# A change to a kernel

A Trainium2 kernel in Tile for eight cores. Each change is traced through the code before it is run; then its result is given, and at the end why.

## The inputs

From the reference program:

~~~python
kernel_name = 'mk_recurrent_d1_jaxref_r2_9564ea'
_drawn_inputs = setup_float32
def setup_float32(seed: int=0):
    np.random.seed(seed)
    _w = jnp.asarray
    def _L0_attn_setup():
        import jax, jax.numpy as jnp
        import numpy as np
        D_MODEL = 1024
        N_HEADS = 16
        HEAD_DIM = D_MODEL // N_HEADS
        SCALE = HEAD_DIM ** (-0.5)
        key = jax.random.key(0)
        ks = jax.random.split(key, 9)
        B, L, D = (4, 2048, D_MODEL)
        s = 1.0 / np.sqrt(D)
        inp = {'x': jax.random.normal(ks[0], (B, L, D), dtype=jnp.float32)}
        inp['Wq'] = jax.random.normal(ks[1], (D, D), dtype=jnp.float32) * s
        inp['bq'] = jnp.zeros((D,), dtype=jnp.float32)
        inp['Wk'] = jax.random.normal(ks[2], (D, D), dtype=jnp.float32) * s
        inp['bk'] = jnp.zeros((D,), dtype=jnp.float32)
        inp['Wv'] = jax.random.normal(ks[3], (D, D), dtype=jnp.float32) * s
        inp['bv'] = jnp.zeros((D,), dtype=jnp.float32)
        inp['Wo'] = jax.random.normal(ks[4], (D, D), dtype=jnp.float32) * s
        inp['bo'] = jnp.zeros((D,), dtype=jnp.float32)
        return inp
    _L0_attn_in = _L0_attn_setup()
    def _L0_ffn_setup():
        import jax, jax.numpy as jnp
        import numpy as np
        E = 8
        K = 2
        CAP = 256
        H = 1024
        F = 4096
        key = jax.random.key(0)
        ks = jax.random.split(key, 6)
        inp = {'hidden_states': jax.random.normal(ks[0], (2, 512, H), jnp.float32), 'router_w': jax.random.normal(ks[1], (E, H), jnp.float32) * (0.01 / np.sqrt(H)), 'w1': jax.random.normal(ks[2], (F, H), jnp.float32) * (1.0 / np.sqrt(H)), 'b1': jax.random.normal(ks[3], (F,), jnp.float32) * 0.01, 'w2': jax.random.normal(ks[4], (H, F), jnp.float32) * (1.0 / np.sqrt(F)), 'b2': jax.random.normal(ks[5], (H,), jnp.float32) * 0.01}
        return inp
    _L0_ffn_in = _L0_ffn_setup()
    _d = {'L0_attn_x': _L0_attn_in['x'], 'L0_attn_Wq': _L0_attn_in['Wq'], 'L0_attn_bq': _L0_attn_in['bq'], 'L0_attn_Wk': _L0_attn_in['Wk'], 'L0_attn_bk': _L0_attn_in['bk'], 'L0_attn_Wv': _L0_attn_in['Wv'], 'L0_attn_bv': _L0_attn_in['bv'], 'L0_attn_Wo': _L0_attn_in['Wo'], 'L0_attn_bo': _L0_attn_in['bo'], 'L0_ffn_router_w': _L0_ffn_in['router_w'], 'L0_ffn_w1': _L0_ffn_in['w1'], 'L0_ffn_b1': _L0_ffn_in['b1'], 'L0_ffn_w2': _L0_ffn_in['w2'], 'L0_ffn_b2': _L0_ffn_in['b2']}
    _x0 = _d['L0_attn_x']
    _d['L0_attn_x'] = jax.random.normal(jax.random.fold_in(jax.random.key(0), 1), (4, 1024, 1024), dtype=_x0.dtype)
    del _x0
    return _d
def setup_float32(seed=0):
    import zlib
    import numpy as np
    out = dict(_drawn_inputs(seed))
    spreads = {'L0_attn_bq': (0.0, 0.432),
     'L0_attn_bk': (0.0, 0.333),
     'L0_attn_bv': (0.0, 0.1),
     'L0_attn_bo': (0.0, 2.0)}
    factors = {'L0_ffn_b1': 8.0, 'L0_ffn_b2': 8.0}
    for name, (base, spread) in spreads.items():
        noise = np.random.default_rng([zlib.crc32(name.encode()), seed]).standard_normal(out[name].shape)
        drawn = base * np.exp(spread * noise) if base else spread * noise
        out[name] = jnp.asarray(drawn.astype(out[name].dtype))
    for name, factor in factors.items():
        out[name] = (out[name] * factor).astype(out[name].dtype)
    return out
def setup_inputs():
    return {k: jnp.asarray(v).astype(jnp.bfloat16) for k, v in setup_float32(0).items()}
~~~

## The kernel

This version passes the check below.

~~~python
import contextlib
import concourse.bass as bass
from concourse import mybir
from concourse.masks import make_identity, make_upper_triangular
ACT = mybir.ActivationFunctionType
ALU = mybir.AluOpType
AX = mybir.AxisListType
BF = mybir.dt.bfloat16
F32 = mybir.dt.float32
U32 = mybir.dt.uint32
I32 = mybir.dt.int32
ALL8 = ("core_a", "core_b", "hbm")
LOW4 = ("core_b", "hbm")
GROUPS = [list(range(8))]
NB = 4
D = 1024
CAP = 256.0
NT = 32
NU = 8
NG = 2
H = 512
W = 256
def input_shard_spec():
    return {
        "L0_attn_Wq": (ALL8, None),
        "L0_attn_Wk": (ALL8, None),
        "L0_attn_Wv": (ALL8, None),
        "L0_attn_Wo": (LOW4, None),
        "L0_attn_bq": (ALL8,),
        "L0_attn_bk": (ALL8,),
        "L0_attn_bv": (ALL8,),
        "L0_attn_bo": (LOW4,),
        "L0_ffn_w1": (ALL8, None),
        "L0_ffn_b1": (ALL8,),
        "L0_ffn_w2": (None, ALL8),
        "L0_ffn_b2": (LOW4,),
    }
def kernel(tc, ins, outs):
    nc = tc.nc
    out = outs[0]
    x = ins["L0_attn_x"]
    xrows = x[:, :, :].rearrange("b l d -> (b l) d")
    xquar = x[:, :, :].rearrange("b l (c d) -> (b l c) d", d=W)
    orows = out[:, :, :].rearrange("b l d -> (b l) d")
    pid_s = nc.sync.partition_id()
    kvd = nc.dram_tensor("kvd", [NB * D, 128], BF)
    TT = nc.vector.tensor_tensor
    TS = nc.vector.tensor_scalar
    STT = nc.vector.scalar_tensor_tensor
    COPY = nc.vector.tensor_copy
    MM = nc.tensor.matmul
    def after(inst, dep):
        tc.add_manual_dep(inst.ins, dep.ins.name, mybir.DependencyInfo(
            mybir.DependencyClass.Sync, mybir.DependencyReason.DATA), reason="pace")
        return inst
    with (
        tc.sbuf_pool(name="const", bufs=1) as cp,
        tc.sbuf_pool(name="big", bufs=1) as bp,
        tc.sbuf_pool(name="work", bufs=2) as wp,
        tc.psum_pool(name="ps", bufs=2) as pp,
        contextlib.ExitStack() as early,
        contextlib.ExitStack() as late,
        tc.manual_schedule(engines={mybir.EngineType.PE, mybir.EngineType.DVE,
                                    mybir.EngineType.Activation, mybir.EngineType.Pool}),
    ):
        ep = early.enter_context(tc.sbuf_pool(name="early", bufs=1))
        pid_v = nc.vector.partition_id()
        rwn = ep.tile([8, D], BF, name="rwn")
        nc.scalar.dma_start(out=rwn[:], in_=ins["L0_ffn_router_w"][:, :])
        wnat = {n: ep.tile([128, D], BF, name="n_" + n) for n in ("Wk", "Wv", "Wq")}
        nc.scalar.dma_start(out=wnat["Wk"][:], in_=ins["L0_attn_Wk"][:, :])
        xs = ep.tile([128, NB, D], BF, name="xs")
        for b in range(NB):
            nc.sync.dma_start(out=xs[:, b, :], in_=x[b, bass.ds(pid_s * 128, 128), :])
        nc.sync.dma_start(out=wnat["Wv"][:], in_=ins["L0_attn_Wv"][:, :])
        bias_b = cp.tile([128, 7], BF, name="bias_b")
        for i, n in enumerate(("bq", "bk", "bv")):
            nc.sync.dma_start(out=bias_b[:, i:i + 1], in_=ins["L0_attn_" + n][:].rearrange("(p o) -> p o", o=1))
        nc.sync.dma_start(
            out=bias_b[:, 3:7], in_=ins["L0_ffn_b1"][:].rearrange("(t p) -> p t", p=128),
            allow_slow_non_contiguous=True)
        w1n = ep.tile([128, 4, D], BF, name="w1n")
        w2n = ep.tile([128, 8, 512], BF, name="w2n")
        won = ep.tile([128, 2, D], BF, name="won")
        bob = cp.tile([128, W], BF, name="bob")
        b2b = cp.tile([128, W], BF, name="b2b")
        ident = cp.tile([128, 128], BF, name="ident")
        make_identity(nc, ident[:])
        ones = cp.tile([128, 128], BF, name="ones")
        nc.vector.memset(ones[:], 1.0)
        triu = ep.tile([128, 128], BF, name="triu")
        make_upper_triangular(nc, triu[:])
        trim = ep.tile([128, 128], BF, name="trim")
        nc.gpsimd.tensor_tensor(out=trim[:], in0=triu[:], in1=ones[:], op=ALU.subtract)
        iota = ep.tile([128, 128], BF, name="iota")
        nc.gpsimd.iota(iota[:], [[1, 128]], base=0, channel_multiplier=0, allow_small_or_imprecise_dtypes=True)
        iota8 = cp.tile([128, 8], F32, name="iota8")
        nc.gpsimd.iota(iota8[:], [[1, 8]], base=0, channel_multiplier=0, allow_small_or_imprecise_dtypes=True)
        iotp = cp.tile([128, 1], F32, name="iotp")
        nc.gpsimd.iota(iotp[:], [[0, 1]], base=0, channel_multiplier=1, allow_small_or_imprecise_dtypes=True)
        iott = ep.tile([128, NT], F32, name="iott")
        nc.gpsimd.iota(iott[:], [[1, NT]], base=0, channel_multiplier=0, allow_small_or_imprecise_dtypes=True)
        iotL = ep.tile([128, 4, 16], BF, name="iotL")
        nc.gpsimd.iota(iotL[:], [[0, 4], [1, 16]], base=1, channel_multiplier=0, allow_small_or_imprecise_dtypes=True)
        iotc = cp.tile([128, 4], F32, name="iotc")
        nc.gpsimd.iota(iotc[:], [[1, 4]], base=0, channel_multiplier=0, allow_small_or_imprecise_dtypes=True)
        mhalf = cp.tile([128, 1], F32, name="mhalf")
        nc.vector.memset(mhalf[:], -0.5)
        onesf = cp.tile([128, H], BF, name="onesf")
        nc.vector.memset(onesf[:], 1.0)
        segm = ep.tile([128, 16, NT], BF, name="segm")
        nc.gpsimd.memset(segm[:], 1.0)
        nc.gpsimd.memset(segm[:, :, 0:1], 0.0)
        def blocks(ap, n=8):
            return [ap[:, k * 128:(k + 1) * 128] for k in range(n)]
        def evac(dst, src, eng):
            if eng == "A":
                return nc.scalar.copy(dst, src)
            if eng == "V":
                return COPY(out=dst, in_=src)
            n = dst.shape[1] // 2
            nc.scalar.copy(dst[:, :n], src[:, :n])
            return COPY(out=dst[:, n:], in_=src[:, n:])
        def transposed(srcs):
            ps = pp.tile([128, 8, 128], BF, name="tps", bufs=2)
            for j, s in enumerate(srcs):
                nc.tensor.transpose(ps[:, j, :], s, ident[:])
            return ps
        def transpose8(dst, srcs, eng):
            return evac(dst, transposed(srcs)[:], eng)
        fillers = []
        def fill(n=1):
            for _ in range(min(n, len(fillers))):
                fillers.pop(0)()
        def ln_part(xt, h, st6=None):
            if st6 is None:
                st6 = wp.tile([128, 2, 6], F32, name="st6")
            nc.vector.bn_stats(out=st6[:, h, :], in_=xt[:, h * 512:(h + 1) * 512])
            return st6
        def ln_stats(xt, stat, rstd, st6=None):
            if st6 is None:
                st6 = ln_part(xt, 0)
            ln_part(xt, 1, st6)
            nc.vector.bn_aggr(out=stat, in_=st6[:])
            TS(out=rstd, in0=stat[:, 1:2], scalar1=1e-5, scalar2=None, op0=ALU.add)
        def ln_rstd(rstd):
            nc.gpsimd.tensor_tensor(out=rstd, in0=rstd, in1=mhalf[:], op=ALU.pow)
        def ln_apply(xt, stat, rstd):
            xn = wp.tile([128, D], BF, name="xn")
            TS(out=xn[:], in0=xt, scalar1=stat[:, 0:1], scalar2=rstd, op0=ALU.subtract, op1=ALU.mult)
            return xn
        def exchange(dst, src, stream, **kw):
            with tc.collective(replica_groups=GROUPS, shared_outs=[dst], shared_ins=[],
                               sems=1, stream=stream) as cc:
                (recv,) = cc.sems
                inc = cc.remote_dma_broadcast_einops(dst, src, remote_sem=recv, **kw)
                return cc.wait_inc(recv, inc, acquire=[dst], acquire_for_writing=[])
        wT = {}
        def make_wT(n, eng):
            wT[n] = cp.tile([128, 8, 128], BF, name="T_" + n)
            return transpose8(wT[n][:], blocks(wnat[n]), eng)
        stat = ep.tile([128, NB, 2], F32, name="stat")
        rstd = ep.tile([128, NB], F32, name="rstd")
        lps = pp.tile([128, NB + 1, 8], F32, name="sm", bufs=1)
        rT = {}
        xnb = {}
        xT = {}
        def raw_T(b, eng):
            rT[b] = ep.tile([128, 8, 128], BF, name="rT", bufs=2)
            transpose8(rT[b][:], blocks(xs[:, b, :]), eng)
        def logits(b):
            for k in range(8):
                MM(lps[:, b, :], lhsT=rT[b][:, k, :], rhs=rwT[:, k, :], start=(k == 0), stop=(k == 7))
        def normalize(b):
            xnb[b] = ln_apply(xs[:, b, :], stat[:, b, :], rstd[:, b:b + 1])
        def xn_T(xn, eng):
            xo = wp.tile([128, 8, 128], BF, name="xo", bufs=4)
            return xo, transpose8(xo[:], blocks(xn), eng)
        def send_x(b, xo):
            xT[b] = bp.tile([128, 8, 8, 128], BF, name=f"xT{b}", tag="xT", bufs=4)
            exchange(xT[b][:], xo[:], "x", repeat="R p k t -> S p R k t")
        def own_stats(b, st6=None):
            ln_stats(xs[:, b, :], stat[:, b, :], rstd[:, b:b + 1], st6)
        own_stats(0)
        ln_rstd(rstd[:, 0:1])
        part = ln_part(xs[:, 1, :], 0)
        rwT = ep.tile([128, 8, 8], BF, name="rwT")
        rps = pp.tile([128, 8, 8], BF, name="tps", bufs=2)
        for k in range(8):
            nc.tensor.transpose(rps[:, k, :], rwn[:, k * 128:(k + 1) * 128], ident[:8, :8])
        nc.scalar.copy(rwT[:], rps[:])
        raw_T(0, "A")
        for k in range(8):
            MM(lps[:, NB, :], lhsT=ones[:], rhs=rwT[:, k, :], start=(k == 0), stop=(k == 7))
        raw_T(1, "A")
        normalize(0)
        own_stats(1, part)
        xo, _ = xn_T(xnb[0], "V")
        send_x(0, xo)
        logits(0)
        ln_rstd(rstd[:, 1:2])
        own_stats(2)
        raw_T(2, "A")
        logits(1)
        ln_rstd(rstd[:, 2:3])
        own_stats(3)
        raw_T(3, "A")
        logits(2)
        ln_rstd(rstd[:, 3:4])
        normalize(1)
        logits(3)
        lraw = ep.tile([128, NB + 1, 8], F32, name="lraw")
        COPY(out=lraw[:], in_=lps[:])
        lg = ep.tile([128, NB, 8], F32, name="lg")
        top = ep.tile([128, NB, 8], F32, name="top")
        idx = ep.tile([128, NB, 8], U32, name="idx")
        pay = ep.tile([128, NB, 4], F32, name="pay")
        ex4 = ep.tile([128, NB, 8], F32, name="ex4")
        se = ep.tile([128, NB], F32, name="se")
        TT(out=lg[:], in0=lraw[:, NB:NB + 1, :].to_broadcast([128, NB, 8]),
           in1=stat[:, :, 0:1].to_broadcast([128, NB, 8]), op=ALU.mult)
        TT(out=lg[:], in0=lraw[:, 0:NB, :], in1=lg[:], op=ALU.subtract)
        TT(out=lg[:], in0=lg[:], in1=rstd[:].unsqueeze(2).to_broadcast([128, NB, 8]), op=ALU.mult)
        for b in range(NB):
            nc.vector.max(out=top[:, b, :], in_=lg[:, b, :])
        TT(out=ex4[:], in0=top[:], in1=top[:, :, 0:1].to_broadcast([128, NB, 8]), op=ALU.subtract)
        nc.scalar.activation(ex4[:], ex4[:], ACT.Exp)
        xo, _ = xn_T(xnb[1], "A")
        make_wT("Wk", "A")
        make_wT("Wv", "A")
        for b in range(NB):
            nc.vector.max_index(out=idx[:, b, :], in_max=top[:, b, :], in_values=lg[:, b, :])
        COPY(out=pay[:, :, 0:2], in_=idx[:, :, 0:2])
        nc.vector.tensor_reduce(out=se[:], in_=ex4[:], axis=AX.X, op=ALU.add)
        nc.vector.reciprocal(out=se[:], in_=se[:])
        TT(out=pay[:, :, 2:4], in0=ex4[:, :, 0:2], in1=se[:].unsqueeze(2).to_broadcast([128, NB, 2]), op=ALU.mult)
        pall = ep.tile([128, 8, NB, 4], F32, name="pall")
        exchange(pall[:], pay[:], "r", repeat="R p b v -> S p R b v")
        def mine(ap):
            return ap.rearrange("p (b r) -> p b r", r=8)[:, :, bass.ds(pid_v, 1)]
        vals = ep.tile([128, NB, 7], BF, name="vals")
        COPY(out=vals[:, :, 0:1], in_=iotp[:].unsqueeze(1).to_broadcast([128, NB, 1]))
        TS(out=vals[:, :, 1:2], in0=mine(iott[:]), scalar1=1.0, scalar2=None, op0=ALU.add)
        COPY(out=vals[:, :, 3:4], in_=stat[:, :, 0:1])
        COPY(out=vals[:, :, 5:6], in_=rstd[:].unsqueeze(2))
        TT(out=vals[:, :, 4:5], in0=stat[:, :, 0:1], in1=vals[:, :, 3:4], op=ALU.subtract)
        TT(out=vals[:, :, 6:7], in0=rstd[:].unsqueeze(2), in1=vals[:, :, 5:6], op=ALU.subtract)
        send_x(1, xo)
        bias = cp.tile([128, 7], F32, name="bias")
        COPY(out=bias[:], in_=bias_b[:])
        carry = cp.tile([128, NB], F32, name="carry")
        phk = {}
        kvs = {}
        def proj(w, xt, half):
            ps = pp.tile([128, 512], F32, name="mm", bufs=3)
            for k in range(8):
                MM(ps[:], lhsT=wT[w][:, k, :], rhs=xt[:, half * 4:half * 4 + 4, k, :],
                   start=(k == 0), stop=(k == 7))
            return ps
        def phi_act(ps, col):
            ex = wp.tile([128, 512], BF, name="phe")
            nc.scalar.activation(ex[:], ps[:], ACT.Exp, bias=bias[:, col:col + 1])
            re = wp.tile([128, 512], BF, name="phr")
            act = nc.scalar.activation(re[:], ps[:], ACT.Relu, bias=bias[:, col:col + 1])
            return ex, re, act
        def phi_sum(ex, re, tag="ph"):
            ph = wp.tile([128, 512], BF, name=tag)
            STT(out=ph[:], in0=ex[:], scalar=1.0, in1=re[:], op0=ALU.min, op1=ALU.add)
            return ph
        psk = {}
        def k_proj(b, half):
            psk[b, half] = phi_act(proj("Wk", xT[b], half), 1)
            return psk[b, half][2]
        def k_phi(b, half):
            phk[b, half] = phi_sum(*psk[b, half][:2])
        def k_half(b, half):
            k_proj(b, half)
            k_phi(b, half)
        def v_half(b, half):
            v_proj(b, half)
            v_sum(b, half)
        psv = {}
        def v_proj(b, half):
            psv[b, half] = proj("Wv", xT[b], half)
        def v_sum(b, half, between=None):
            kv = ep.tile([128, H], F32, name="kv", bufs=2)
            STT(out=kv[:], in0=psv[b, half][:], scalar=bias[:, 2:3], in1=phk[b, half][:], op0=ALU.add, op1=ALU.mult,
                accum_out=carry[:, b:b + 1] if half == 0 else None)
            kvs[b, half] = ep.tile([128, H], BF, name="kvs", bufs=2)
            if between:
                between()
            nc.vector.tensor_tensor_scan(
                out=kvs[b, half][:], data0=onesf[:], data1=kv[:],
                initial=(0.0 if half == 0 else carry[:, b:b + 1]), op0=ALU.mult, op1=ALU.add)
        def kv_store(b, half):
            ps = pp.tile([128, 4, 128], BF, name="kps", bufs=1)
            for j in range(4):
                nc.tensor.transpose(ps[:, j, :], kvs[b, half][:, j * 128:(j + 1) * 128], ident[:])
            kvt = ep.tile([128, 4, 128], BF, name="kvt", bufs=2)
            nc.scalar.copy(kvt[:], ps[:])
            r0 = b * D + half * H
            nc.sync.dma_start(out=kvd[r0:r0 + H, :].rearrange("(j p) c -> p j c", p=128), in_=kvt[:])
        pe = ep.tile([128, 4, NT], F32, name="pe")
        COPY(out=pe[:].rearrange("p v (b r) -> p v b r", r=8), in_=pall[:].rearrange("p r b v -> p v b r"))
        oh = ep.tile([128, 16, NT], BF, name="oh")
        for j in range(2):
            TT(out=oh[:, j * 8:(j + 1) * 8, :], in0=iota8[:].unsqueeze(2).to_broadcast([128, 8, NT]),
               in1=pe[:, j, :].unsqueeze(1).to_broadcast([128, 8, NT]), op=ALU.is_equal)
        run = ep.tile([128, 16, NT], BF, name="run")
        nc.vector.tensor_tensor_scan(
            out=run[:].rearrange("p a t -> p (a t)"), data0=segm[:].rearrange("p a t -> p (a t)"),
            data1=oh[:].rearrange("p a t -> p (a t)"), initial=0.0, op0=ALU.mult, op1=ALU.add)
        ev1 = k_proj(0, 0)
        for ft in range(4):
            after(nc.sync.dma_start(out=w1n[:, ft, :], in_=ins["L0_ffn_w1"][ft * 128:(ft + 1) * 128, :]), ev1)
        after(nc.sync.dma_start(out=wnat["Wq"][:], in_=ins["L0_attn_Wq"][:, :]), ev1)
        pos = pp.tile([128, 16, NT], F32, name="sm", bufs=1)
        MM(pos[:], lhsT=trim[:], rhs=oh[:], start=True, stop=False)
        MM(pos[:], lhsT=ones[:], rhs=run[:], start=False, stop=False)
        MM(pos[:, 8:16, :], lhsT=ones[:], rhs=run[:, 0:8, NT - 1:NT].to_broadcast([128, 8, NT]),
           start=False, stop=True)
        kp = ep.tile([128, 16, NT], BF, name="kp")
        STT(out=kp[:], in0=pos[:], scalar=CAP, in1=oh[:], op0=ALU.is_le, op1=ALU.mult)
        kj = ep.tile([128, 2, NT], F32, name="kj")
        nc.vector.tensor_reduce(
            out=kj[:], in_=kp[:].rearrange("p (j e) t -> p j t e", j=2), axis=AX.X, op=ALU.add)
        kept = ep.tile([128, NT], BF, name="kept")
        TT(out=kept[:], in0=kj[:, 0, :], in1=kj[:, 1, :], op=ALU.max)
        krun = ep.tile([128, NT], BF, name="krun")
        nc.vector.tensor_tensor_scan(
            out=krun[:], data0=onesf[:, :NT], data1=kept[:], initial=0.0, op0=ALU.mult, op1=ALU.add)
        pj = ep.tile([128, 2, NT], F32, name="pj")
        TT(out=pj[:], in0=kj[:], in1=pe[:, 2:4, :], op=ALU.mult)
        TT(out=vals[:, :, 2:3], in0=mine(pj[:, 0, :]), in1=mine(pj[:, 1, :]), op=ALU.add)
        v_proj(0, 0)
        pk = pp.tile([128, 2, NT], F32, name="sm", bufs=1)
        MM(pk[:, 0, :], lhsT=trim[:], rhs=kept[:], start=True, stop=False)
        MM(pk[:, 0, :], lhsT=ones[:], rhs=krun[:], start=False, stop=True)
        MM(pk[:, 1, :], lhsT=ones[:], rhs=kept[:], start=True, stop=True)
        si = ep.tile([128, 3, NT], I32, name="si")
        STT(out=si[:, 0, :], in0=pk[:, 0, :], scalar=127.0, in1=kept[:], op0=ALU.add, op1=ALU.mult)
        TS(out=si[:, 1, :], in0=si[:, 0, :], scalar1=127, scalar2=None, op0=ALU.bitwise_and)
        TS(out=si[:, 2, :], in0=si[:, 0, :], scalar1=7, scalar2=None, op0=ALU.arith_shift_right)
        hif = ep.tile([128, NB, 1], F32, name="hif")
        COPY(out=hif[:], in_=mine(si[:, 1, :]))
        lof = ep.tile([128, NB, 1], F32, name="lof")
        COPY(out=lof[:], in_=mine(si[:, 2, :]))
        ohl = ep.tile([128, NB, 16], BF, name="ohl")
        TT(out=ohl[:], in0=iotL[:], in1=lof[:].to_broadcast([128, NB, 16]), op=ALU.is_equal)
        rhsB = ep.tile([128, NB, 7, 16], BF, name="rhsB")
        TT(out=rhsB[:], in0=ohl[:].unsqueeze(2).to_broadcast([128, NB, 7, 16]),
           in1=vals[:].unsqueeze(3).to_broadcast([128, NB, 7, 16]), op=ALU.mult)
        ohh = ep.tile([128, NB, 128], BF, name="ohh")
        for b in range(NB):
            TS(out=ohh[:, b, :], in0=iota[:], scalar1=hif[:, b, 0:1], scalar2=None, op0=ALU.is_equal)
        fl = ep.tile([128, 2, NT], F32, name="fl")
        STT(out=fl[:, 0, :], in0=pk[:, 1, :], scalar=0.0, in1=iott[:], op0=ALU.is_gt, op1=ALU.mult)
        TS(out=fl[:, 1, :], in0=pk[:, 1, :], scalar1=128.0, scalar2=64.0, op0=ALU.is_ge, op1=ALU.mult)
        k_proj(0, 1)
        pl = pp.tile([128, 112], F32, name="sm", bufs=1)
        for b in range(NB):
            MM(pl[:], lhsT=ohh[:, b, :], rhs=rhsB[:, b, :, :].rearrange("p v s -> p (v s)"), start=(b == 0), stop=(b == NB - 1))
        slo = ep.tile([128, 112], BF, name="slo")
        ev = COPY(out=slo[:], in_=pl[:])
        for i in range(4):
            after(nc.sync.dma_start(out=w2n[:, 2 * i:2 * i + 2, :], in_=ins["L0_ffn_w2"][i * 256:(i + 1) * 256, :].rearrange(
                "(t p) f -> p t f", p=128)), ev)
        sla = ep.tile([128, 8, 112], BF, name="sla")
        exchange(sla[:], slo[:], "r", repeat="R p v -> S p R v")
        w1T = cp.tile([128, 4, 8, 128], BF, name="w1T")
        w2T = cp.tile([128, 4, D], BF, name="w2T")
        woT = cp.tile([128, 8, W], BF, name="woT")
        def fill_w1(ft):
            fillers.append(lambda: transpose8(w1T[:, ft, :, :], blocks(w1n[:, ft, :]), "AV"[ft % 2]))
        def fill_wo(et):
            fillers.append(lambda: transpose8(woT[:, :, et * 128:(et + 1) * 128], blocks(won[:, et, :]), "V"))
        def fill_w2(hh):
            def go():
                ps = transposed([w2n[:, 2 * hh + j, ft * 128:(ft + 1) * 128] for ft in range(4) for j in range(2)])
                COPY(out=w2T[:, :, hh * 256:(hh + 1) * 256], in_=ps[:].rearrange("p (f j) h -> p f (j h)", j=2))
            fillers.append(go)
        for ft in range(4):
            fill_w1(ft)
        fillers.append(lambda: make_wT("Wq", "A"))
        for hh in range(4):
            fill_w2(hh)
        for et in range(2):
            fill_wo(et)
        k_phi(0, 0)
        v_sum(0, 0)
        normalize(2)
        v_proj(0, 1)
        xo2, _ = xn_T(xnb[2], "A")
        k_proj(1, 0)
        kv_store(0, 0)
        sl = ep.tile([128, 7, 16], F32, name="sl")
        def merge(a, b):
            nc.vector.tensor_reduce(out=sl[:, a:b, :].rearrange("p v s -> p (v s)"),
                                    in_=sla[:, :, a * 16:b * 16].rearrange("p r v -> p v r"), axis=AX.X, op=ALU.add)
        merge(0, 3)
        tokf = ep.tile([128, 16], F32, name="tokf")
        STT(out=tokf[:], in0=sl[:, 1, :], scalar=128.0, in1=sl[:, 0, :], op0=ALU.mult, op1=ALU.add)
        tokc = ep.tile([128, 16], F32, name="tokc")
        TS(out=tokc[:], in0=tokf[:], scalar1=-128.0, scalar2=0.0, op0=ALU.add, op1=ALU.max)
        own = ep.tile([128, NG, 1], U32, name="own")
        COPY(out=own[:], in_=tokc[:].rearrange("p (g r) -> p g r", g=NG)[:, :, bass.ds(pid_v, 1)])
        xg = [ep.tile([128, D], BF, name=f"xg{g}") for g in range(NG)]
        gat = []
        for g in range(NG):
            gat.append(nc.gpsimd.indirect_dma_start(
                out=xg[g][:], out_offset=None, in_=xrows,
                in_offset=bass.IndirectOffsetOnAxis(ap=own[:, g, :], axis=0)))
        merge(3, 7)
        gst2 = ep.tile([128, 2, 16], F32, name="gst2")
        slv = sl[:, 3:7, :].rearrange("p (k h) s -> p k h s", h=2)
        TT(out=gst2[:], in0=slv[:, :, 0, :], in1=slv[:, :, 1, :], op=ALU.add)
        gst = ep.tile([128, 2, NG, 1], F32, name="gst")
        for k in range(2):
            COPY(out=gst[:, k, :, :], in_=gst2[:, k, :].rearrange("p (g r) -> p g r", g=NG)[:, :, bass.ds(pid_v, 1)])
        k_phi(0, 1)
        fill()
        v_proj(1, 0)
        gT = {}
        xng = {}
        def g_apply(g):
            xng[g] = ln_apply(xg[g][:], gst[:, 0, g, :], gst[:, 1, g, :])
        def send_g(g, xo):
            gT[g] = bp.tile([128, 8, 8, 128], BF, name=f"gT{g}", tag="xT", bufs=4)
            exchange(gT[g][:], xo[:], "x", repeat="R p k t -> S p R k t")
        g_apply(0)
        xo, ev = xn_T(xng[0], "V")
        send_g(0, xo)
        after(nc.sync.dma_start(out=won[:], in_=ins["L0_attn_Wo"][:, :].rearrange("(t p) d -> p t d", p=128)), ev)
        after(nc.sync.dma_start(out=bob[:], in_=ins["L0_attn_bo"][:].partition_broadcast(128)), ev)
        after(nc.sync.dma_start(out=b2b[:], in_=ins["L0_ffn_b2"][:].partition_broadcast(128)), ev)
        v_sum(0, 1)
        k_phi(1, 0)
        k_proj(1, 1)
        g_apply(1)
        xog1, _ = xn_T(xng[1], "A")
        v_sum(1, 0)
        kv_store(0, 1)
        fill()
        ix4 = ep.tile([128, 16, 4], F32, name="ix4")
        STT(out=ix4[:], in0=tokc[:].unsqueeze(2).to_broadcast([128, 16, 4]), scalar=4.0,
            in1=iotc[:].unsqueeze(1).to_broadcast([128, 16, 4]), op0=ALU.mult, op1=ALU.add)
        own4 = cp.tile([128, NU, 1], U32, name="own4")
        COPY(out=own4[:], in_=ix4[:].rearrange("p (u a) c -> p u (a c)", u=NU)[:, :, bass.ds(pid_v, 1)])
        hp4 = ep.tile([128, 16, 4], F32, name="hp4")
        TS(out=hp4[:], in0=sl[:, 2, :].unsqueeze(2).to_broadcast([128, 16, 4]),
           scalar1=0.5, scalar2=None, op0=ALU.mult)
        hp = cp.tile([128, NU, 1], F32, name="hp")
        COPY(out=hp[:], in_=hp4[:].rearrange("p (u a) c -> p u (a c)", u=NU)[:, :, bass.ds(pid_v, 1)])
        tok = cp.tile([128, 16], U32, name="tok")
        COPY(out=tok[:], in_=tokc[:])
        toks = cp.tile([128, 16], U32, name="toks")
        tk2 = ep.tile([128, 16], F32, name="tk2")
        TS(out=tk2[:], in0=sl[:, 1, :], scalar1=0.5, scalar2=32768.0, op0=ALU.is_lt, op1=ALU.mult)
        STT(out=toks[:], in0=tokf[:], scalar=-128.0, in1=tk2[:], op0=ALU.add, op1=ALU.add)
        TT(out=fl[:, 1, :], in0=fl[:, 1, :], in1=iott[:], op=ALU.add)
        flm = ep.tile([128, 2], F32, name="flm")
        nc.vector.tensor_reduce(out=flm[:, 0:1], in_=fl[:, 0, :], axis=AX.X, op=ALU.max)
        nc.vector.tensor_reduce(out=flm[:, 1:2], in_=fl[:, 1, :], axis=AX.X, op=ALU.min)
        fli = cp.tile([128, 2], I32, name="fli")
        ev = COPY(out=fli[:], in_=flm[:])
        v_proj(1, 1)
        k_phi(1, 1)
        kv_store(1, 0)
        v_sum(1, 1)
        normalize(3)
        fill(3)
        xo3, _ = xn_T(xnb[3], "A")
        send_x(2, xo2)
        send_x(3, xo3)
        send_g(1, xog1)
        kv_store(1, 1)
        fill(4)
        first = nc.sync.value_load(fli[0:1, 1:2], min_val=0, max_val=127)
        copies = iter(range(NT - 1, -1, -1))
        def copy_tiles(n, dep):
            for t in [t for _, t in zip(range(n), copies)]:
                after(nc.sync.dma_start(
                    out=orows[t * 128:(t + 1) * 128, :], in_=xrows[t * 128:(t + 1) * 128, :], cond=(first <= t)), dep)
        kvg, pq, ctr, hT, s2 = {}, {}, {}, {}, {}
        def gather_kv(g):
            kvg[g] = lp.tile([128, 8, 128], BF, name="kvg", bufs=2)
            for r in range(8):
                nc.gpsimd.indirect_dma_start(
                    out=kvg[g][:, r, :], out_offset=None, in_=kvd[:, :],
                    in_offset=bass.IndirectOffsetOnAxis(ap=tok[:, g * 8 + r:g * 8 + r + 1], axis=0))
        def gather_x(u):
            nc.gpsimd.indirect_dma_start(
                out=xf[:, u, :], out_offset=None, in_=xquar,
                in_offset=bass.IndirectOffsetOnAxis(ap=own4[:, u, :], axis=0))
        def q_proj(g):
            pq[g] = [phi_sum(*phi_act(proj("Wq", gT[g], half), 0)[:2], "pq") for half in range(2)]
        def context(g):
            kps = pp.tile([128, 8, 128], BF, name="tps", bufs=2)
            for r in range(8):
                nc.tensor.transpose(kps[:, r, :], kvg[g][:, r, :], ident[:])
            ctx = lp.tile([128, 2, 4, 4, 128], BF, name="ctx")
            for half in range(2):
                for a in range(2):
                    STT(out=ctx[:, a, 0, 2 * half:2 * half + 2, :], in0=kps[:, half * 4 + a:half * 4 + 4:2, :], scalar=0.125,
                        in1=pq[g][half][:].rearrange("p (i a t) -> p a i t", a=2, t=128)[:, a, :, :],
                        op0=ALU.mult, op1=ALU.mult)
            COPY(out=ctx[:, :, 1, :, :], in_=ctx[:, :, 0, :, :])
            COPY(out=ctx[:, :, 2:4, :, :], in_=ctx[:, :, 0:2, :, :])
            ctr[g] = lp.tile([128, 8, 4, 128], BF, name="ctr", bufs=2)
            exchange(ctr[g][:], ctx[:].rearrange("p a c i t -> p (a c) i t"), "c",
                     rearrange="R p S i t -> S p R i t")
        def ffn1(q, then={}, n=0, fts=range(4)):
            if q > 1 and 0 in fts:
                hT[q] = hT[q - 2]
            for ft in fts:
                ps = pp.tile([128, 512], F32, name="mm", bufs=3)
                for k in range(8):
                    MM(ps[:], lhsT=w1T[:, ft, k, :], rhs=gT[q // 2][:, (q % 2) * 4:(q % 2) * 4 + 4, k, :],
                       start=(k == 0), stop=(k == 7))
                act = nc.scalar.activation(hT[q][:, ft, :], ps[:], ACT.Gelu, bias=bias[:, 3 + ft:4 + ft])
                copy_tiles(n, act)
                then.get(ft, lambda: None)()
        def ffn2(u, then={}, n=0):
            yt = lp.tile([128, 2, 2, H], BF, name="yt", bufs=2)
            for a in range(2):
                t0 = (u % 2) * 256 + a * 128
                for h in range(2):
                    ps = pp.tile([128, 512], F32, name="mm", bufs=3)
                    for ft in range(4):
                        MM(ps[:], lhsT=hT[u // 2][:, ft, t0:t0 + 128], rhs=w2T[:, ft, h * H:h * H + H],
                           start=(ft == 0), stop=(ft == 3))
                    ev = nc.scalar.copy(yt[:, a, h, :], ps[:])
                    copy_tiles(n if h else 0, ev)
                    then.get(2 * a + h, lambda: None)()
            yr[u] = lp.tile([128, 8, W], BF, name="yr", bufs=4)
            exchange(yr[u][:], yt[:].rearrange("p a h (c e) -> p (a h c) e", e=W), "y", rearrange="R p S e -> S p R e")
        def out_proj(u):
            sps = pp.tile([128, W], F32, name="sps", bufs=1)
            for r in range(8):
                MM(sps[:], lhsT=ctr[u // 4][:, r, u % 4, :], rhs=woT[:, r, :], start=(r == 0), stop=(r == 7))
            s2[u] = lp.tile([128, W], F32, name="s2", bufs=4)
            TT(out=s2[u][:], in0=sps[:], in1=bob[:], op=ALU.add)
            TS(out=s2[u][:], in0=s2[u][:], scalar1=hp[:, u, 0:1], scalar2=None, op0=ALU.mult)
        def finish_sum(u):
            y = yr[u]
            fin[u] = lp.tile([128, W], F32, name="f", bufs=6)
            TT(out=y[:, 0:4, :], in0=y[:, 0:4, :], in1=y[:, 4:8, :], op=ALU.add)
            TT(out=y[:, 0:2, :], in0=y[:, 0:2, :], in1=y[:, 2:4, :], op=ALU.add)
            TT(out=fin[u][:], in0=y[:, 0, :], in1=y[:, 1, :], op=ALU.add)
            TT(out=fin[u][:], in0=fin[u][:], in1=b2b[:], op=ALU.add)
        def finish(u):
            f = fin[u]
            th = lp.tile([128, W], F32, name="th", bufs=2)
            nc.scalar.activation(th[:], f[:], ACT.Tanh, scale=hp[:, u, 0:1])
            TT(out=f[:], in0=f[:], in1=s2[u][:], op=ALU.mult)
            STT(out=f[:], in0=th[:], scalar=1.0, in1=f[:], op0=ALU.add, op1=ALU.mult)
            res = lp.tile([128, W], BF, name="res", bufs=2)
            TT(out=res[:], in0=f[:], in1=xf[:, u, :], op=ALU.add)
            og[u] = lp.tile([128, 8, W], BF, name="og", bufs=4)
            exchange(og[u][:], res[:], "o", repeat="R p e -> S p R e")
        def scatter(u):
            for a in range(2):
                sc = nc.gpsimd.indirect_dma_start(
                    out=orows, out_offset=bass.IndirectOffsetOnAxis(
                        ap=toks[:, u * 2 + a:u * 2 + a + 1], axis=0),
                    in_=og[u][:, 4 * a:4 * a + 4, :].rearrange("p c e -> p (c e)"), in_offset=None,
                    bounds_check=NB * D - 1, oob_is_err=False)
                tc.declare_no_dep(sc.ins, group="scatter", reason="distinct rows")
                tc.add_to_no_dep_group("scatter", sc.ins)
        hT[0] = cp.tile([128, 4, H], BF, name="hT0")
        hT[1] = cp.tile([128, 4, H], BF, name="hT1")
        q_proj(0)
        ffn1(0)
        fill()
        k_half(2, 0)
        fill()
        v_half(2, 0)
        ffn1(1, fts=(0, 1))
        kv_store(2, 0)
        last = nc.values_load(fli[0:1, 0:1], min_val=0, max_val=NT - 1,
                              skip_runtime_bounds_check_because="a tile index from a max over 0..31")
        def kv_half(b, half):
            k_half(b, half)
            v_half(b, half)
            kv_store(b, half)
        with tc.If(last >= 20):
            kv_half(2, 1)
            with tc.If(last >= 24):
                kv_half(3, 0)
                with tc.If(last >= 28):
                    kv_half(3, 1)
        early.close()
        lp = late.enter_context(tc.sbuf_pool(name="late", bufs=1, reuse_waits="tile"))
        xf = lp.tile([128, NU, W], BF, name="xf")
        yr, fin, og = {}, {}, {}
        def both(*calls):
            def go():
                for fn, u in calls:
                    fn(u)
            return go
        gather_kv(0)
        gather_kv(1)
        for u in range(NU):
            gather_x(u)
        ffn1(1, n=1, fts=(2, 3))
        ffn2(0, n=1)
        ffn2(1, n=1)
        context(0)
        q_proj(1)
        ffn2(2, {1: both((finish_sum, 0)), 3: both((finish_sum, 1))}, n=1)
        ffn2(3, n=1)
        context(1)
        ffn1(2, {0: both((finish_sum, 2)), 1: both((out_proj, 0)), 2: both((finish_sum, 3), (out_proj, 1), (finish, 0)),
                 3: both((finish, 1))}, n=2)
        ffn2(4, {0: both((out_proj, 2)), 2: both((out_proj, 3), (finish, 2))}, n=2)
        ffn2(5, {0: both((out_proj, 4), (finish, 3)), 2: both((out_proj, 5))}, n=6)
        for u in range(4):
            scatter(u)
        ffn1(3, {0: both((out_proj, 6)), 1: both((out_proj, 7), (finish_sum, 4)), 2: both((finish, 4)),
                 3: both((finish_sum, 5), (finish, 5))})
        ffn2(6)
        scatter(4)
        scatter(5)
        ffn2(7)
        finish_sum(6)
        finish(6)
        finish_sum(7)
        finish(7)
        scatter(6)
        scatter(7)
~~~

## The check

Each version is built for the chip and then run in the instruction-level simulator with its race detector on. The run must end, and the outputs must be finite and agree with the reference within bounds. A version can fail by a data race, a semaphore race, a deadlock, NaN or inf, wrong values, a read of memory that it has not written, or a refusal by the build. The simulator fills memory that was never written with NaN and refuses most reads of bytes that still belong to an earlier tile. Tile gives a tile its slot at its first write; tiles of one tag take their slots in the order in which the code first writes them, while other ready work may be reordered; a deadlock over slots is found when the kernel is built.

## Change 1, to the kernel above

~~~diff
--- before.py
+++ after.py
@@ -371,7 +371,7 @@
         w2T = cp.tile([128, 4, D], BF, name="w2T")
         woT = cp.tile([128, 8, W], BF, name="woT")
         def fill_w1(ft):
-            fillers.append(lambda: transpose8(w1T[:, ft, :, :], blocks(w1n[:, ft, :]), "AV"[ft % 2]))
+            fillers.append(lambda: transpose8(w1T[:, ft, :, :], blocks(w1n[:, ft, :]), "A"))
         def fill_wo(et):
             fillers.append(lambda: transpose8(woT[:, :, et * 128:(et + 1) * 128], blocks(won[:, et, :]), "V"))
         def fill_w2(hh):
@@ -388,11 +388,9 @@
             fill_wo(et)
         k_phi(0, 0)
         v_sum(0, 0)
-        normalize(2)
         v_proj(0, 1)
-        xo2, _ = xn_T(xnb[2], "A")
         k_proj(1, 0)
-        kv_store(0, 0)
+        fill()
         sl = ep.tile([128, 7, 16], F32, name="sl")
         def merge(a, b):
             nc.vector.tensor_reduce(out=sl[:, a:b, :].rearrange("p v s -> p (v s)"),
@@ -417,9 +415,9 @@
         gst = ep.tile([128, 2, NG, 1], F32, name="gst")
         for k in range(2):
             COPY(out=gst[:, k, :, :], in_=gst2[:, k, :].rearrange("p (g r) -> p g r", g=NG)[:, :, bass.ds(pid_v, 1)])
+        v_proj(1, 0)
+        kv_store(0, 0)
         k_phi(0, 1)
-        fill()
-        v_proj(1, 0)
         gT = {}
         xng = {}
         def g_apply(g):
@@ -430,17 +428,24 @@
         g_apply(0)
         xo, ev = xn_T(xng[0], "V")
         send_g(0, xo)
-        after(nc.sync.dma_start(out=won[:], in_=ins["L0_attn_Wo"][:, :].rearrange("(t p) d -> p t d", p=128)), ev)
-        after(nc.sync.dma_start(out=bob[:], in_=ins["L0_attn_bo"][:].partition_broadcast(128)), ev)
-        after(nc.sync.dma_start(out=b2b[:], in_=ins["L0_ffn_b2"][:].partition_broadcast(128)), ev)
         v_sum(0, 1)
         k_phi(1, 0)
         k_proj(1, 1)
+        fill()
         g_apply(1)
+        v_proj(1, 1)
         xog1, _ = xn_T(xng[1], "A")
         v_sum(1, 0)
         kv_store(0, 1)
+        normalize(2)
+        fill(2)
+        xo2, _ = xn_T(xnb[2], "A")
+        send_x(2, xo2)
         fill()
+        k_phi(1, 1)
+        v_sum(1, 1)
+        kv_store(1, 0)
+        send_g(1, xog1)
         ix4 = ep.tile([128, 16, 4], F32, name="ix4")
         STT(out=ix4[:], in0=tokc[:].unsqueeze(2).to_broadcast([128, 16, 4]), scalar=4.0,
             in1=iotc[:].unsqueeze(1).to_broadcast([128, 16, 4]), op0=ALU.mult, op1=ALU.add)
@@ -463,18 +468,6 @@
         nc.vector.tensor_reduce(out=flm[:, 1:2], in_=fl[:, 1, :], axis=AX.X, op=ALU.min)
         fli = cp.tile([128, 2], I32, name="fli")
         ev = COPY(out=fli[:], in_=flm[:])
-        v_proj(1, 1)
-        k_phi(1, 1)
-        kv_store(1, 0)
-        v_sum(1, 1)
-        normalize(3)
-        fill(3)
-        xo3, _ = xn_T(xnb[3], "A")
-        send_x(2, xo2)
-        send_x(3, xo3)
-        send_g(1, xog1)
-        kv_store(1, 1)
-        fill(4)
         first = nc.sync.value_load(fli[0:1, 1:2], min_val=0, max_val=127)
         copies = iter(range(NT - 1, -1, -1))
         def copy_tiles(n, dep):
@@ -509,6 +502,7 @@
             ctr[g] = lp.tile([128, 8, 4, 128], BF, name="ctr", bufs=2)
             exchange(ctr[g][:], ctx[:].rearrange("p a c i t -> p (a c) i t"), "c",
                      rearrange="R p S i t -> S p R i t")
+        acts = {}
         def ffn1(q, then={}, n=0, fts=range(4)):
             if q > 1 and 0 in fts:
                 hT[q] = hT[q - 2]
@@ -518,6 +512,7 @@
                     MM(ps[:], lhsT=w1T[:, ft, k, :], rhs=gT[q // 2][:, (q % 2) * 4:(q % 2) * 4 + 4, k, :],
                        start=(k == 0), stop=(k == 7))
                 act = nc.scalar.activation(hT[q][:, ft, :], ps[:], ACT.Gelu, bias=bias[:, 3 + ft:4 + ft])
+                acts[q] = act
                 copy_tiles(n, act)
                 then.get(ft, lambda: None)()
         def ffn2(u, then={}, n=0):
@@ -567,15 +562,20 @@
                     bounds_check=NB * D - 1, oob_is_err=False)
                 tc.declare_no_dep(sc.ins, group="scatter", reason="distinct rows")
                 tc.add_to_no_dep_group("scatter", sc.ins)
+        xf = cp.tile([128, NU, W], BF, name="xf")
         hT[0] = cp.tile([128, 4, H], BF, name="hT0")
         hT[1] = cp.tile([128, 4, H], BF, name="hT1")
         q_proj(0)
-        ffn1(0)
-        fill()
+        kv_store(1, 1)
+        for u in range(NU):
+            gather_x(u)
+        ffn1(0, {ft: fill for ft in range(4)})
+        after(nc.sync.dma_start(out=won[:], in_=ins["L0_attn_Wo"][:, :].rearrange("(t p) d -> p t d", p=128)), acts[0])
+        after(nc.sync.dma_start(out=bob[:], in_=ins["L0_attn_bo"][:].partition_broadcast(128)), acts[0])
+        after(nc.sync.dma_start(out=b2b[:], in_=ins["L0_ffn_b2"][:].partition_broadcast(128)), acts[0])
         k_half(2, 0)
-        fill()
         v_half(2, 0)
-        ffn1(1, fts=(0, 1))
+        ffn1(1, {0: fill, 1: fill}, fts=(0, 1))
         kv_store(2, 0)
         last = nc.values_load(fli[0:1, 0:1], min_val=0, max_val=NT - 1,
                               skip_runtime_bounds_check_because="a tile index from a max over 0..31")
@@ -586,12 +586,13 @@
         with tc.If(last >= 20):
             kv_half(2, 1)
             with tc.If(last >= 24):
+                normalize(3)
+                send_x(3, xn_T(xnb[3], "V")[0])
                 kv_half(3, 0)
                 with tc.If(last >= 28):
                     kv_half(3, 1)
         early.close()
         lp = late.enter_context(tc.sbuf_pool(name="late", bufs=1, reuse_waits="tile"))
-        xf = lp.tile([128, NU, W], BF, name="xf")
         yr, fin, og = {}, {}, {}
         def both(*calls):
             def go():
@@ -599,29 +600,29 @@
                     fn(u)
             return go
         gather_kv(0)
-        gather_kv(1)
-        for u in range(NU):
-            gather_x(u)
         ffn1(1, n=1, fts=(2, 3))
         ffn2(0, n=1)
         ffn2(1, n=1)
+        gather_kv(1)
         context(0)
         q_proj(1)
         ffn2(2, {1: both((finish_sum, 0)), 3: both((finish_sum, 1))}, n=1)
         ffn2(3, n=1)
         context(1)
         ffn1(2, {0: both((finish_sum, 2)), 1: both((out_proj, 0)), 2: both((finish_sum, 3), (out_proj, 1), (finish, 0)),
-                 3: both((finish, 1))}, n=2)
-        ffn2(4, {0: both((out_proj, 2)), 2: both((out_proj, 3), (finish, 2))}, n=2)
-        ffn2(5, {0: both((out_proj, 4), (finish, 3)), 2: both((out_proj, 5))}, n=6)
-        for u in range(4):
+                 3: both((finish, 1))}, n=1)
+        ffn2(4, {0: both((out_proj, 2)), 2: both((out_proj, 3), (finish, 2))}, n=1)
+        ffn2(5, {0: both((out_proj, 4), (finish, 3)), 2: both((out_proj, 5))}, n=1)
+        ffn1(3, {0: both((out_proj, 6)), 1: both((out_proj, 7), (finish_sum, 4)), 2: both((finish, 4)),
+                 3: both((finish_sum, 5), (finish, 5))}, n=4)
+        for u in range(2):
             scatter(u)
-        ffn1(3, {0: both((out_proj, 6)), 1: both((out_proj, 7), (finish_sum, 4)), 2: both((finish, 4)),
-                 3: both((finish_sum, 5), (finish, 5))})
         ffn2(6)
-        scatter(4)
-        scatter(5)
+        for u in range(2, 4):
+            scatter(u)
         ffn2(7)
+        for u in range(4, 6):
+            scatter(u)
         finish_sum(6)
         finish(6)
         finish_sum(7)
~~~

### Trace

**Step 1. The diff, in order.**
- `fill_w1`: evacuation always "A" (ACT). Touches PSUM `tps`, `w1T`.
- `normalize(2)` and `xn_T(xnb[2])` move later; `kv_store(0, 0)` moves; a `fill()` moves ahead of the merge. Tags `xn`, `xo`, `kps`, `kvs`.
- `v_proj(1, 0)` precedes `k_phi(0, 1)`. Tag `mm`.
- Loads of `won`, `bob`, `b2b` move after `ffn1(0)`.
- `v_proj(1,1)`, `k_phi(1,1)`, `v_sum(1,1)`, `send_x(2)`, `send_g(1)` are reordered; b=3 leaves the straight path. Tag `xT`.
- `acts` is added; `xf` moves to `cp`; `gather_x` is early; `kv_store(1,1)` follows `q_proj(0)`.
- Fills become callbacks in `ffn1(0)` and `ffn1(1)`.
- `normalize(3)` and `send_x(3)` go inside `tc.If(last >= 24)`.
- `gather_kv(1)` moves after `ffn2(1)`.
- Copy counts change; scatters 0..5 move. Tag `og`.

**Step 2. Fillers.** The list holds 4 w1, 1 Wq, 4 w2, 2 wo = 11. New calls before `q_proj(0)`: 1 + 1 + 2 + 1 = 5, so w1 0..3 and Wq are ready. `{ft: fill for ft in range(4)}` takes the four w2; `{0: fill, 1: fill}` takes the two wo. `then.get(ft, ...)()` calls `fill()` with n=1. `w2T` is complete before `ffn2(0)`, `woT` before `out_proj(0)`. The `won` load is traced after `ffn1(0)` and before the wo transposes, so the reads follow their writer. `acts[0]` holds the ft=3 activation by then. `bob` and `b2b` are loaded before `out_proj(0)` and `finish_sum(0)`.

**Step 3. `mm`, three slots.** Order: k00, v00, k01, v01, k10, v10, k11, v11, then two q tiles. Three places back, v00 is read by `v_sum(0, 0)`, which precedes k10; v01 is read by `v_sum(0, 1)`, which precedes k11; k10's activations precede v11. v10 is read by `v_sum(1, 0)`, which precedes the first q tile. No later reader is awaited.

**Step 4. Other early rings.** `phe`/`phr` (2): k10 reuses k00 after `k_phi(0,0)`; k11 reuses k01 after `k_phi(0,1)`; q_proj follows `k_phi(1,0)` and `k_phi(1,1)`. `ph` (2): `k_phi(1,0)` follows `v_sum(0,0)`, `k_phi(1,1)` follows `v_sum(0,1)`, `k_phi(2,0)` follows `v_sum(1,0)`. `kvs` (2): v_sum(1,0) follows `kv_store(0,0)`; v_sum(1,1) follows `kv_store(0,1)`; v_sum(2,0) follows `kv_store(1,0)`; (2,1) follows `kv_store(1,1)`. `xn` (2): xn0, xn1, xg0, xg1, xn2, xn3, each previous transpose precedes. `carry[:, 1]` is written in v_sum(1,0) before (1,1) reads it.

**Step 5. `xT`, four slots.** Order: x0→0, x1→1, g0→2, x2→3, g1→0, x3→1. g1 needs the b=0 projections, all earlier. x3 needs `v_proj(1,1)`, earlier. `xo` has four slots; xo2 reuses the first, sent long before.

**Step 6. Does the collective inside the If diverge between cores?** `last` comes from `pk[:, 1, :]`, a ones-matmul over `kept`, itself computed from the exchanged `pall`. Every core holds the same value. The first choices fill 8 × 256 = 2048 places, about 16 tiles, and the `j=1` positions start above CAP for any expert with over 256 first choices, so `last` is probably near 17 and the branch is skipped. Batch 3 is only read when `last >= 24`, and the send is in that branch ahead of `kv_half(3, 0)`. Whether the builder allows a collective there is not printed; a small risk stays.

**Step 7. Space.** `xf` is 8·256·2 = 4096 bytes. It leaves `late` and enters `cp`, so the late-phase total is unchanged. In the early phase, constants near 42 KiB, `xT` 64, work 20 and early near 70 give about 196 KiB, under the roughly 208 KiB the Trainium skill calls usable on its SBUF page. `own4` is written before `gather_x` reads it.

**Step 8. Output copies.** Through `ffn2(3)` the count is 2+2+2+2+2 = 10. `ffn1(2)` adds 4 → 14, `ffn2(4)` 2 → 16, `ffn2(5)` 2 → 18, `ffn1(3, n=4)` up to 16 → 32. `zip(range(n), copies)` tests the range first, so no tile is lost. All 32 copies precede `scatter(0)`, and the overlap on `orows` orders them.

**Step 9. Late rings except `og`.** `yr` (4): yr4 in `ffn2(4)` follows `finish_sum(0)`; yr6 and yr7 follow finish_sum 2 and 3. `s2` (4): s2[4] follows `finish(0)`, s2[5] `finish(1)`, s2[6] `finish(2)`, s2[7] `finish(3)`. `f` (6): f6 follows `finish(0)`. `kvg` two slots for two uses.

**Step 10. `og`, four slots.** `og[u] = lp.tile([128, 8, W], BF, name="og", bufs=4)`, written by `exchange(og[u][:], res[:], "o", ...)`. The only reader is `scatter(u)`. Writes: og0 and og1 in `ffn1(2)`, og2 in `ffn2(4)`, og3 in `ffn2(5)`. All four slots are now full. Before the change `for u in range(4): scatter(u)` came next. Now `ffn1(3)` comes next, and its callback 2 calls `finish(4)`: og4 is the fifth tile and needs og0's slot. og0's release needs `scatter(0)`, which stands after the whole of `ffn1(3)`. `finish(5)` likewise needs og1 with `scatter(1)` still ahead.

**Step 11. Can `scatter(0)` overtake the exchange of unit 4?** It is `nc.gpsimd.indirect_dma_start`, on Pool, and `tc.manual_schedule` lists `EngineType.Pool`, so Pool keeps written order. If the exchange issues or waits on Pool, Pool stops at og4's write, waiting for a release that only its own later scatter gives. The issuing engine of `remote_dma_broadcast_einops` is not printed. Placement hints at Pool: the passing code puts sends separately from `xn_T`, and the change moves `gather_kv(1)` behind `ffn2(1)`, as though Pool gathers would hold back the y exchanges. If the exchange were on an engine outside the list, `scatter(0)` could run: its copies wait only on the ft=3 Gelu, which does not wait for og4, and the cycle would open.

**Step 12. Later scatters.** og6 would follow `scatter(2)`, og7 `scatter(3)`; only units 4 and 5 are inverted.

**Step 13. Weighing.** Fillers, rings, copies and space hold. The conditional collective is a lesser build risk. The `og` ring has a fifth and a sixth writer ahead of the first reader, with Pool in written order, so the forecast is a slot deadlock found at the build; the doubt is the unseen issuing engine.

Verdict before the run: it deadlocks (chance of passing: 23 in 100).

### Result

The version deadlocked.

~~~text
concourse.bass_interp.DeadlockException: Deadlock detected!
Tile og_1714 (needed by I-1715, InstRemoteDMABroadcastHostgenTriggerAnt from kernel.py::153) is waiting for a slot of tag 'og' (without tag= or offset=, a tile's tag is its name) of pool 'late' (bufs=4); all of that tag's slots are held by og_1475, og_1498, og_1553, og_1595.
If the tiles on a line above must be live at the same time, raise bufs= for their tag or give some of them another tag.
Core 0, ins I-1716, InstRegisterAlu from kernel.py::153 deadlocked waiting for instruction I-1715, InstRemoteDMABroadcastHostgenTriggerAnt from kernel.py::153 to start in instruction I-1716
Core 0, ins I-1717, InstRemoteDMABroadcastHostgenTriggerAnt from kernel.py::156 deadlocked waiting for instruction I-1715, InstRemoteDMABroadcastHostgenTriggerAnt from kernel.py::153 to complete in instruction I-1717
Core 0, ins I-1717, InstRemoteDMABroadcastHostgenTriggerAnt from kernel.py::156 deadlocked waiting for instruction I-1716, InstRegisterAlu from kernel.py::153 to start in instruction I-1717
Core 0, ins I-1718, InstRemoteWaitInc from kernel.py::157 deadlocked waiting for instruction I-1717, InstRemoteDMABroadcastHostgenTriggerAnt from kernel.py::156 to complete in instruction I-1718
Core 0, ins I-1718, InstRemoteWaitInc from kernel.py::157 deadlocked waiting for instruction I-1715, InstRemoteDMABroadcastHostgenTriggerAnt from kernel.py::153 to start in instruction I-1718
Core 0, ins I-1743, InstRemoteDMABroadcastHostgenTriggerAnt from kernel.py::153 deadlocked waiting for instruction I-1715, InstRemoteDMABroadcastHostgenTriggerAnt from kernel.py::153 to start in instruction I-1743
Core 0, ins I-1743, InstRemoteDMABroadcastHostgenTriggerAnt from kernel.py::153 deadlocked waiting for instruction I-1718, InstRemoteWaitInc from kernel.py::157 to start in instruction I-1743
Core 0, ins I-1744, InstRegisterAlu from kernel.py::153 deadlocked waiting for instruction I-1
~~~

## Trying a fix

Step 10 found it. The message, cut at its end, shows og_1714 (unit 4), needed by I-1715, waiting on four slots held by og_1475, og_1498, og_1553, og_1595 (units 0 to 3). Repair: scatters 0 and 1 before finishes 4 and 5, all output copies before both.

~~~diff
--- before.py
+++ after.py
@@ -614,8 +614,6 @@
         ffn2(4, {0: both((out_proj, 2)), 2: both((out_proj, 3), (finish, 2))}, n=1)
         ffn2(5, {0: both((out_proj, 4), (finish, 3)), 2: both((out_proj, 5))}, n=1)
-        ffn1(3, {0: both((out_proj, 6)), 1: both((out_proj, 7), (finish_sum, 4)), 2: both((finish, 4)),
-                 3: both((finish_sum, 5), (finish, 5))}, n=4)
-        for u in range(2):
-            scatter(u)
+        ffn1(3, {0: both((out_proj, 6)), 1: both((out_proj, 7), (finish_sum, 4)), 2: both((scatter, 0), (finish, 4)),
+                 3: both((finish_sum, 5), (scatter, 1), (finish, 5))}, n=5)
         ffn2(6)
         for u in range(2, 4):
~~~

Eighteen copies precede `ffn1(3)`. With `n=5` its first three passes add 5, 5 and 4, so all 32 precede `scatter(0)`. Each scatter then frees a slot before og4 or og5; scatters 2 and 3 already precede og6 and og7. Space is unchanged, whereas `bufs=6` would add 8 KiB near the limit. `scatter(0)` waits for the ft=2 Gelu, which needs no `og` slot. The conditional send remains the main risk of a hidden fault. Chance of passing: 83 in 100.

The patched version passed the check.

The run confirms that the patched version passes the check; it was not run on a chip. The patch cures the fault: `scatter(0)` and `scatter(1)` free their slots before `finish(4)` and `finish(5)`. It gives up the change's placing of those two after `ffn1(3)` and paces its copies by `n=5`. Both could instead stand before `ffn1(3)`, with earlier copy counts raised. The estimate for `bufs=6` was not tested.

## Why change 1 failed

The deciding rule is that a tile takes its slot at its first write, while a listed engine keeps its written order. The first half comes from the section on the check, the second from `tc.manual_schedule`, which lists Pool. That the send sits on Pool is likely; no engine is printed. Before the change, `for u in range(4): scatter(u)` stood before `ffn1(3, ...)`.

On a chip. The build stops while the instructions are being ordered, so no program exists and nothing reaches a chip.

The trace in hindsight. Step 10 decided the case. Recounted, these hold: 11 fillers, the copy totals of 10, 14, 16, 18 and 32, and the `mm`, `xT`, `xo`, `yr`, `s2` and `f` rings. Step 12 holds too, and the patched version leaves scatters 2 and 3 where the change put them.

Step 11 rested on something not printed, the engine that issues the broadcast. The result shows that `scatter(0)` did not overtake the send, though no engine is printed. Of that step's two ways to hold Pool, issuing or waiting, only the issue can count: `cc.wait_inc` as called here only declares that the semaphore will gain a count, and holds no engine. The lesser doubt of step 6, a collective inside `tc.If(last >= 24)`, stands in the patched version, which the check accepted. Step 7's space total was approximate, and the patched version, which allocates the same tiles, was built.

To carry over. When a change moves the readers of a ring of tiles past further writers, and both run in written order on one engine, check each tile that reuses a slot, callbacks included: the last use of one of the tiles that hold the tag's slots must stand ahead of its first write. A reader on an engine that does not wait behind that write may still free the slot in time.
